# A change to a kernel

A Trainium2 kernel in raw Bass. Each change is traced through the code before it is run; then its result is given, and at the end why.

## The inputs

From the reference program:

~~~python
kernel_name = 'mk_conv_preact_d4_conv_nchw256_r4_1f32fe'
~~~

The reference program's inputs, by name, type and shape:

~~~text
x: float32 [16, 64, 16, 16]
L0_conv_pre_w: float32 [64, 64]
L0_conv_pre_b: float32 [64]
L0_conv_pre_gn_g: float32 [64]
L0_conv_pre_gn_b: float32 [64]
L0_conv_sp_w1: float32 [64, 16]
L0_conv_sp_b1: float32 [16]
L0_conv_sp_w2: float32 [16, 16]
L0_conv_sp_b2: float32 [16]
L0_conv_alpha_w: float32 [16, 24]
L0_conv_alpha_b: float32 [24]
L0_conv_mu_w: float32 [16, 24]
L0_conv_mu_b: float32 [24]
L0_conv_sigma_w: float32 [16, 24]
L0_conv_sigma_b: float32 [24]
L0_conv_mix_w: float32 [16, 24]
L0_conv_mix_b: float32 [24]
L0_conv_gate_w: float32 [16, 4]
L0_conv_gate_b: float32 [4]
L0_conv_post_w: float32 [64, 64]
L0_conv_post_b: float32 [64]
L0_conv_post_gn_g: float32 [64]
L0_conv_post_gn_b: float32 [64]
L1_conv_W_in: float32 [296, 64]
L1_conv_conv_w: float32 [160, 1, 3, 3]
L1_conv_conv_b: float32 [160]
L1_conv_dt_bias: float32 [8]
L1_conv_A_log: float32 [8]
L1_conv_D: float32 [8]
L1_conv_ln_g: float32 [128]
L1_conv_ln_b: float32 [128]
L1_conv_W_out: float32 [64, 128]
L2_conv_Wq: float32 [64, 64]
L2_conv_bq: float32 [64]
L2_conv_Wk: float32 [64, 64]
L2_conv_bk: float32 [64]
L2_conv_Wv: float32 [64, 64]
L2_conv_bv: float32 [64]
L2_conv_Wo: float32 [64, 64]
L2_conv_bo: float32 [64]
L3_conv_weight: float32 [64, 64, 3, 3]
L3_conv_bias: float32 [64]
L3_conv_off_w: float32 [18, 64, 3, 3]
L3_conv_off_b: float32 [18]
L3_conv_mask_w: float32 [9, 64, 3, 3]
L3_conv_mask_b: float32 [9]
~~~

## The kernel

This version passes the check below. Parts that the changes do not touch are left out, as marked.

~~~python
from contextlib import ExitStack
import numpy as np
import concourse.bass as bass
from concourse import mybir
F32 = mybir.dt.float32
BF16 = mybir.dt.bfloat16
ALU = mybir.AluOpType
ACT = mybir.ActivationFunctionType
AX = mybir.AxisListType
B, C, H, W = 16, 64, 16, 16
N = H * W
P = 128
NP = B // 2
EPS = 1e-5
G0, NB, S0 = 4, 6, 16
NPAR = 4 * NB + 1
DI, NH1, HD1, DS1 = 128, 8, 16, 16
HP, WP = H + 2, W + 2
W3 = 3
NH2, HD2 = 8, 8
NQ = B // 4
WEIGHED = (2, 3, 4, 5, 6, 7)
ONES_PAIR = 1.0019378662109375
def ds(start, size):
    return bass.ds(start, size)
def from_turn(n, first):
    return not isinstance(n, int) or n >= first
class Memory:
    semaphores = None
    def __init__(self, nc, name):
        self.nc, self.name, self.ctx = nc, name, ExitStack()
    def __enter__(self):
        self.ctx.__enter__()
        return self
    def __exit__(self, *a):
        return self.ctx.__exit__(*a)
    def sb(self, name, shape, dt=F32):
        return self.ctx.enter_context(self.nc.sbuf_tensor(f"{self.name}_{name}", shape, dt))
    def ps(self, name, shape, dt=F32):
        return self.ctx.enter_context(self.nc.psum_tensor(f"{self.name}_{name}", shape, dt))
    def sem(self, name):
        return Memory.semaphores.enter_context(self.nc.semaphore(f"{self.name}_{name}"))
    def sems(self, names):
        return [self.sem(n) for n in names.split()]
class Steps:
    def __init__(self, eng, sem, n=0):
        self.eng, self.sem, self.n = eng, sem, n
    def __call__(self, ins):
        ins.then_inc(self.sem, 1)
        self.n += 1
        self.eng.wait_ge(self.sem, self.n)
    def free(self, ins):
        ins.then_inc(self.sem, 1)
        self.n += 1
    def settle(self):
        self.eng.wait_ge(self.sem, self.n)
class NormSignals:
    def __init__(self, mem):
        self.own, self.stats_ready, self.mean_ready, self.sp_ready, self.spread_ready, self.var_ready, self.sd_ready = (
            mem.sems("norm_own norm_stats norm_mean norm_sp norm_spread norm_var norm_sd"))
        self.norms = self.own_steps = 0
        self.x_bn, self.x_stats = mem.sb("x_bn", [P, NP, 6]), mem.sem("x_stats")
class GroupNorm:
    def __init__(self, mem, signals, name, avg, mean, spread, of_x=0):
        self.signals = signals
        signals.norms += 1
        self.turn = signals.norms
        self.avg, self.mean, self.spread = avg, mean, spread
        self.of_x = of_x
        self.bn, self.mv = signals.x_bn if of_x else mem.sb(name + "_bn", [P, NP, 6]), mem.sb(name + "_mv", [P, NP, 2])
        self.d, self.sp, self.var, self.sd, self.scale, self.shift = (
            mem.sb(f"{name}_{n}", [P, NP]) for n in ("d", "sp", "var", "sd", "scale", "shift"))
    def vector(self, dve, source=None, bias=None, gamma=None, beta=None):
        on, turn = self.signals, self.turn
        step = Steps(dve, on.own, on.own_steps)
# ... lines 76 to 105 left out
    def tensor(self, pe):
        on, turn = self.signals, self.turn
        pe.wait_ge(on.stats_ready, turn)
        pe.matmul(self.mean, self.avg[:], self.mv[:, :, 0], start=True, stop=True).then_inc(on.mean_ready, 1)
        pe.wait_ge(on.sp_ready, turn)
        pe.matmul(self.spread, self.avg[:], self.var[:], start=True, stop=True).then_inc(on.spread_ready, 1)
    def scalar(self, act):
        on, turn = self.signals, self.turn
        act.wait_ge(on.var_ready, turn)
        act.activation(self.sd[:], self.sp[:], ACT.Sqrt).then_inc(on.sd_ready, 1)
# ... lines 116 to 130 left out
    def load(self, sp, layers):
        for layer in layers:
            for dst, src in self.loads[layer]:
                sp.dma_start(dst, src).then_inc(self.loaded[layer], 16)
    def wait(self, eng, layer):
        eng.wait_ge(self.loaded[layer], 16 * len(self.loads[layer]))
    def named(self, names):
        return [self.tile[n] for n in names.split()]
def layer0(nc, ins, signals, weights, x, avg2, stacks):
    with Memory(nc, "L0") as m:
# ... lines 141 to 160 left out
        (uu_ready, e_ready, poly_ready, t_ready, t_used, norm2_ready, out_ready, added, odd_added) = m.sems(
            "uu_ready e_ready poly_ready t_ready t_used norm2_ready out_ready added odd_added")
        with nc.Block() as block:
# ... lines 164 to 179 left out
            def _(sp):
                sp.dma_start(avg2[:], ins["avg2"]).then_inc(avg_in, 16)
                for h in range(2):
                    half = slice(4 * h, 4 * h + 4)
                    sp.dma_start(x[:, half], ins["x"].rearrange("(n e) c h w -> (e c) n (h w)", e=2)[:, half]).then_inc(x_in[h], 16)
                weights.load(sp, range(4))
            @block.vector
            def _(dve):
# ... lines 188 to 195 left out
                def y1_pair(p):
                    if p % 2 == 0:
                        dve.wait_ge(y1_ready, p // 2 + 1)
                    return y1[:, p, :]
# ... lines 200 to 234 left out
                with dve.Fori(0, NP // 2) as i:
                    for q in range(2):
# ... lines 237 to 241 left out
                        dve.wait_ge(poly_ready, NB * k + NB)
                        dve.wait_ge(e_ready, k + 1)
                        dve.wait_ge(t_used, k + 1)
                        dve.tensor_tensor(t[:, q], poly[:, q], ex[:, q], ALU.mult).then_inc(t_ready, 1)
                def y2_pair(p):
                    dve.wait_ge(t_used, (p | 1) + 3)
                    return y2[:, p, :]
# ... lines 249 to 285 left out
            def _(act):
# ... lines 287 to 292 left out
                act.wait_ge(s1_ready, 1)
                act.activation(h1[:], s1, ACT.Gelu_apprx_tanh, scale=1.0 / N, bias=b_s1[0:32, :]).then_inc(h1_ready, 1)
                act.wait_ge(s2_ready, 1)
                act.activation(h2[:], s2, ACT.Gelu_apprx_tanh, bias=b_s2[:]).then_inc(h2_ready, 1)
                act.wait_ge(exp_in, 1)
                act.activation(ealpha[:], alpha[:], ACT.Exp).then_inc(exp_out, 1)
                act.activation(esigma[:], sigma[:], ACT.Exp).then_inc(exp_out, 1)
                act.activation(mix[:], par[:, :, 3 * NB:4 * NB], ACT.Exp, scale=-1.0).then_inc(exp_out, 1)
                act.activation(gate[:], par[:, :, NPAR - 1], ACT.Exp, scale=-1.0).then_inc(exp_out, 1)
                act.wait_ge(exp_out, 4)
                act.activation(lnsigma[:], esigma[:], ACT.Ln, bias=1.0).then_inc(exp_out, 1)
                with act.Fori(0, NP // 4) as i:
                    for turn in range(4):
# ... lines 306 to 310 left out
                        act.wait_ge(uu_ready, NB * (k + 1))
                        act.activation(ex[:, q], uu[:, q], ACT.Exp, scale=-1.0).then_inc(e_ready, 1)
                gn_2.scalar(act)
                act.wait_ge(norm2_ready, 1)
# ... lines 315 to 317 left out
def pad_stack(pool, edge_ready, xpad, stack):
    pool.memset(xpad[:], 0.0).then_inc(edge_ready, 1)
    pool.wait_ge(edge_ready, 1)
    pool.memset(stack[C:P, :, H * WP + WP:HP * WP], 0.0).then_inc(edge_ready, 1)
def send_stack(eng, e, xpad_ready, stack_in, xpad, stack):
    for g in range(NQ):
        eng.wait_ge(xpad_ready, 2 * g + 2)
        src = xpad[:, 2 * g:2 * g + 2, :]
        dst = stack[:, 4 * g:4 * g + 4, :].rearrange("p (n e) s -> p n e s", e=2)
        eng.dma_start(dst[0:C, :, e, :], src[C * e:C * e + C]).then_inc(stack_in[g], 16)
        eng.dma_start(dst[C:P, :, e, 0:(HP - 1) * WP], src[C * e:C * e + C, :, WP:HP * WP]).then_inc(stack_in[g], 16)
def image(stack, b, n=1):
    return stack[:, ds(b, n), :].rearrange("p n (r c) -> p n r c", c=WP)
def tap(stack, b, g, n=1):
    r, c = (0, g) if g < 3 else (2, g - 3)
    return image(stack, b, n)[:, :, r:r + H, c:c + W]
class Stacks:
    def __init__(self, m):
        self.k_st, self.q_st = m.sb("k_st", [P, NQ, 4, 2, 2, N], BF16), m.sb("q_st", [P, NQ, 4, 2, 2, N], BF16)
        self.filled = m.sem("filled")
    def fill_q(self, pool, g):
        pool.memset(self.q_st[:, g].rearrange("p a b c n -> p (a b c n)").bitcast(F32), 0.0).then_inc(self.filled, 1)
    def fill_k(self, pool, g):
        pool.memset(self.k_st[:, g].rearrange("p a b c n -> p (a b c n)").bitcast(F32), ONES_PAIR).then_inc(self.filled, 1)
def layer1(nc, ins, signals, weights, x, avg2):
    with Memory(nc, "L1") as m:
        w_in, cw, w_z, w_dt, w_out, w_out2, ident, center, ones, quarter, vec = weights.named(
            "w_in conv_w w_z w_dt w_out w_out2 ident center ones quarter l1_vec")
# ... lines 346 to 364 left out
        with nc.Block() as block:
            @block.sync
            def _(sp):
                sp.wait_ge(edge_ready, 2)
                send_stack(sp, 0, xpad_ready, stack_in, xpad, stack)
            @block.gpsimd
            def _(pool):
                pad_stack(pool, edge_ready, xpad, stack)
                pool.wait_ge(edge_ready, 2)
                pool.memset(b_t[:], 0.0).then_inc(edge_ready, 1)
            @block.vector
            def _(dve):
# ... lines 377 to 404 left out
                def over_deviation(q):
                    dve.wait_ge(sd_ready, q + 1)
                    dve.reciprocal(sd[:], sd[:]).then_inc(scaled, 1)
                    dve.wait_ge(scaled, 2 * q + 1)
                    dve.tensor_tensor(sd[:], o[:], sd[:], ALU.mult).then_inc(scaled, 1)
                    dve.wait_ge(scaled, 2 * q + 2)
                def add(q):
                    x_quad = x[:, ds(2 * q, 2), :]
                    dve.scalar_tensor_tensor(out=x_quad, in0=sd[:], scalar=b_out[:], in1=x_quad, op0=ALU.add, op1=ALU.add).then_inc(added, 1)
                    dve.wait_ge(added, q + 1)
                    for h in range(2):
                        dve.bn_stats(signals.x_bn[:, ds(2 * q + h, 1), :].rearrange("p i s -> p (i s)"),
                                     x[:, ds(2 * q + h, 1), :].rearrange("p i s -> p (i s)")).then_inc(signals.x_stats, 1)
                def quad(q, first=False, last=False):
                    dve.tensor_copy(b_t[:, :, :, DS1:2 * DS1].rearrange("p h j k -> p (h j) k"),
                                    bt_all[:, ds(q, 1)].rearrange("p q h j k -> p (q h j) k")).then_inc(bt_copied, 1)
# ... lines 421 to 455 left out
            def _(act):
# ... lines 457 to 459 left out
                weights.wait(act, 1)
                act.activation(a_exp[:], vec[:, 6:7], ACT.Exp).then_inc(act_own, 1)
                act.wait_ge(dt_v, 1)
                act.activation(dt_e[:], dt_e[:], ACT.Exp).then_inc(dt_exp, 1)
                act.wait_ge(dt_exp, 1)
                act.wait_ge(act_own, 1)
# ... lines 466 to 468 left out
                def deviation(q):
                    act.wait_ge(o_copied, 2 * q + 4)
                    act.activation(sd[:], var[:], ACT.Sqrt).then_inc(sd_ready, 1)
                def quad(q, first):
                    act.wait_ge(conv_ready, 2 * q + 1)
                    act.wait_ge(y_ready, 2 * q + 2)
                    act.activation(xs[:], xs_ps[:], ACT.Silu, bias=vec[:, 0:1]).then_inc(acts_ready, 1)
                    act.wait_ge(conv_ready, 2 * q + 2)
                    act.activation(zs[:], z_ps[:], ACT.Silu).then_inc(acts_ready, 1)
                    if not first:
                        deviation(q - 1)
                    act.wait_ge(cen_y, q + 1)
                    act.activation(sq[:], t_y, ACT.Square).then_inc(sq_ready, 1)
# ... lines 482 to 487 left out
            def _(pe):
# ... lines 489 to 507 left out
                def conv_bc(q):
                    for g in range(6):
                        rows = slice(0, P if g < 3 else C)
                        for j in range(4):
                            mm = pe.matmul(z_ps[32 * j:32 * j + 32, q, :], w_tap[rows, g, DI:DI + 32], tap(stack[rows], 4 * q + j, g),
                                           start=(g == 0), stop=(g == 5))
                    return mm
                def proj_z(q):
                    for h in range(2):
                        rows = slice(C * h, C * h + C)
                        mm = pe.matmul(z_ps[:, 2 * h:2 * h + 2, :], w_z[rows], image(stack[rows], 4 * q + 2 * h, 2)[:, :, 1 - h:1 - h + H, 1:1 + W],
                                       start=True, stop=True)
                    mm.then_inc(conv_ready, 1)
# ... lines 521 to 570 left out
                for g in range(NQ):
                    for h in range(2):
                        mm = pe.transpose(t_ps[:, g // 2, 2 * (g % 2) + h, :], da[:, g, h * P:(h + 1) * P], ident[:])
                mm.then_inc(da_tps, 1)
                pe.wait_ge(cen_ready, 2)
                pe.wait_ge(bc_ready, 1)
                for g in range(NQ):
                    for h in range(2):
                        mm = pe.transpose(z_ps[:, g, h * P:(h + 1) * P], bc[:, g, h * P:(h + 1) * P], ident[:])
                mm.then_inc(bt_ready, 1)
                pe.wait_ge(y_ready, 2)
                proj_z(0)
                for q in range(NQ - 1):
                    quad(q, True)
                quad(NQ - 1, False)
def layer2(nc, ins, signals, weights, x, avg2, stacks):
    SLOTS = 8
    TOP = 6
    LOADS = 6 + 6
    LAG = 19
    place = lambda step: step + max(step - 2, 0) // 8
    turned_place = lambda n: 9 * n + 10
    place_of_turned = {turned_place(n): n for n in range(B)}
    step_at = {place(step): step for step in range(8 * B)}
    ROWS = range(-LAG, 8 * (B + 2))
    image_of = lambda c: 0 <= c < B
    with Memory(nc, "L2") as m:
        w_q, w_k, w_v, ident, w_o, b_v, vec = weights.named("w_q w_k w_v ident w_o b_v l2_vec")
        xn = m.sb("xn", [P, NP, N])
        parts = m.sb("parts", [P, 4, 2, 3, 2 * N], BF16)
        k_st, q_st = stacks.k_st, stacks.q_st
        v_all, v_x = m.sb("v_all", [P, NP, 2, 2, C]), m.sb("v_x", [P, 2, 2, NH2, 32])
        e = m.sb("e", [P, 8, 2 * N])
        full, rest = (e[:, 4 * k:4 * k + 4].rearrange("p (g s) n -> p g s n", s=2) for k in range(2))
        mx, m_neg, m_parts = m.sb("mx", [P, 2, 2, 8]), m.sb("m_neg", [8, 2, N]), m.sb("m_parts", [8, 2, 2, N], BF16)
        ctx, ctx_r, ctx_n, ctx_c = m.sb("ctx", [P, 2, 2, N]), m.sb("ctx_r", [P, 16]), m.sb("ctx_n", [P, 2, 2, 4 * HD2]), m.sb("ctx_c", [P, P])
        ring, ctx_ps, a_ps = m.ps("ring", [P, 6, 2 * N]), m.ps("ctx_ps", [P, 2 * N]), m.ps("a_ps", [P, 2 * N])
        k_bank = lambda g: [ring[:, 4], ring[:, 5], ctx_ps[:], a_ps[:]][g]
        gn = GroupNorm(m, signals, "gn", avg2, a_ps[:, 0:NP], ctx_ps[:, 0:NP], of_x=3)
        scratch = [nc.dram_tensor(f"L2_{n}_parts", (NQ, 3, 2, HD2, 4, 2, 2 * N), BF16, kind="Internal").ap() for n in "qk"]
        (own, xn_ready, q_ps_ready, k_ps_ready, full_ready, hi_ready, mid_ready, parts_ready, v_ps_ready, v_all_ready,
         pool_own) = m.sems("own xn_ready q_ps_ready k_ps_ready full_ready hi_ready mid_ready parts_ready v_ps_ready v_all_ready pool_own")
        stored = m.sems(" ".join(f"stored_{s}{g}" for g in range(NQ) for s in "qk"))
        stacked = m.sems("stacked0 stacked1 stacked2 stacked3")
        (max_ps, max_read, mx_turned, m_read, m_hi, m_ready, m_stacked, s_ready, e_ready, ev_done, ctx_ready, ctx_turned, ctx_normed, ctx_back,
         ctx_copied, o_ready, o_added, v_x_ready, norm_own, passed) = m.sems(
            "max_ps max_read mx_turned m_read m_hi m_ready m_stacked s_ready e_ready ev_done ctx_ready ctx_turned ctx_normed ctx_back "
            "ctx_copied o_ready o_added v_x_ready norm_own passed")
        def store_parts(eng, g):
            for s in range(2):
                eng.wait_ge(parts_ready, 2 * g + s + 1)
                for b in range(2):
                    dst = scratch[s][g].rearrange("t e d p b n -> b (e d p) t n")[b]
                    eng.dma_start(dst, parts[C * b:C * b + C, g, s]).then_inc(stored[2 * g + s], 16)
        def load_stacks(eng, g, s, slots=(0, 6)):
            eng.wait_ge(stacks.filled, 2 * g + 2)
            eng.wait_ge(stored[2 * g + s], 32)
            for slot, part in list(enumerate(((0, 0, 0, 1, 1, 2), (0, 1, 2, 0, 1, 0))[s]))[slots[0]:slots[1]]:
                src = scratch[s][g, part].rearrange("e d p b n -> (e d) (p b n)")
                dst = (q_st, k_st)[s][slot:P:SLOTS, g]
                eng.dma_start(dst.rearrange("r p b n s -> r (p b n s)"), src).then_inc(stacked[g], 16)
        with nc.Block() as block:
            @block.sync
            def _(sp):
                sp.sem_inc(m_stacked, 128)
                def send_maxima(i, j):
                    n, b = 4 * i + j, j % 2
                    sp.wait_ge(m_ready, n + 1)
                    sp.sem_inc(passed, 1)
                    for h in range(2):
                        for t in range(2):
                            row = C * h + SLOTS * t + TOP
                            dst = q_st[row:row + 1, ds(i, 1), :, b, j // 2, :].rearrange("t i p s -> t (i p) s")
                            sp.dma_start(dst, m_parts[4 * h:4 * h + 4, b, t, :]).then_inc(m_stacked, 16)
                    sp.wait_ge(m_stacked, 64 * n + 192)
                    sp.sem_inc(passed, 1)
# ... lines 647 to 654 left out
            def _(pool):
                pool.memset(v_x[:], 0.0).then_inc(pool_own, 1)
                pool.wait_ge(pool_own, 1)
                pool.memset(v_x[:, :, :, :, HD2:HD2 + 1], 1.0).then_inc(pool_own, 1)
                for g in range(NQ):
                    for s in range(2):
# ... lines 661 to 666 left out
                for n in range(B):
                    i, b = divmod(n, 2)
                    pool.wait_ge(m_read, n + 1)
                    pool.wait_ge(m_stacked, 64 * n + 64)
                    pool.tensor_copy(m_parts[:, b, 0], m_neg[:, b]).then_inc(m_hi, 1)
                    pool.wait_ge(m_hi, n + 1)
                    pool.tensor_tensor(m_parts[:, b, 1], m_neg[:, b], m_parts[:, b, 0], ALU.subtract).then_inc(m_ready, 1)
                    if n > 1:
                        pool.wait_ge(ev_done, 2 * n - 2)
                    pool.tensor_copy(v_x[:, b, :, :, 0:HD2],
                                     v_all[:, i, :, b, :].rearrange("p t (h d) -> p t h d", d=HD2)).then_inc(v_x_ready, 1)
                    if n < 6:
                        g, third = 2 + n // 3, n % 3
# ... lines 680 to 682 left out
            def _(dve):
                gn.vector(dve)
                for p in range(NP):
                    dve.tensor_scalar(xn[:, p, :], x[:, p, :], gn.scale[:, p:p + 1], gn.shift[:, p:p + 1],
                                      ALU.mult, ALU.add).then_inc(xn_ready, 1)
                step = Steps(dve, own)
                for g in range(NQ):
                    for s in range(2):
                        dve.wait_ge(hi_ready, 2 * g + s + 1)
                        if g > 1:
                            dve.wait_ge(parts_ready, 2 * g + s - 3)
                        step(dve.tensor_tensor(rest[:, g % 2, s], full[:, g % 2, s], parts[:, g, s, 0], ALU.subtract))
                        dve.tensor_copy(parts[:, g, s, 1], rest[:, g % 2, s]).then_inc(mid_ready, 1)
                for h in range(2):
                    dve.wait_ge(v_ps_ready, h + 1)
                    dve.tensor_tensor(v_all[:, 4 * h:4 * h + 4].rearrange("p n t e c -> p (n t) (e c)"),
                                      ring[:, 2 * h:2 * h + 2].rearrange("p a (t c) -> p (a t) c", c=P),
                                      b_v[:, :].unsqueeze(1).broadcast_to([P, 8, P]), ALU.add).then_inc(v_all_ready, 1)
                def largest(step):
                    n, k = divmod(step, 8)
                    if k == 0 and n > 1:
                        dve.wait_ge(mx_turned, n - 1)
                    dve.wait_ge(max_ps, step + 1)
                    head = 4 * (k % 2) + k // 2
                    dve.tensor_reduce(mx[:, n % 2, :, head], ring[:, place(step) % 3].rearrange("p (q s) -> p q s", q=2), AX.X, ALU.max).then_inc(max_read, 1)
                def normalize(n):
                    dve.wait_ge(ctx_turned, n + 1)
                    if n:
                        dve.wait_ge(ctx_back, n)
                    cols = a_ps[:, :].rearrange("p (g q j k) -> p (g q) j k", g=2, q=2, j=4)
                    dve.reciprocal(ctx_r[:].rearrange("p (a j) -> p a j", j=4), cols[:, :, :, HD2]).then_inc(norm_own, 1)
                    dve.wait_ge(norm_own, n + 1)
                    for q in range(2):
                        dve.tensor_tensor(ctx_n[:, q].rearrange("p g (j d) -> p g j d", d=HD2), cols[:, q::2, :, 0:HD2],
                                                 ctx_r[:].rearrange("p (g q j) -> p g q j", g=2, q=2)[:, :, q, :].unsqueeze(3).broadcast_to([P, 2, 4, HD2]),
                                                 ALU.mult).then_inc(ctx_normed, 1)
                def add(n):
                    i, b = divmod(n, 2)
                    half = slice(C * b, C * b + C)
                    dve.wait_ge(o_ready, n + 1)
                    dve.scalar_tensor_tensor(out=x[half, i, :], in0=a_ps[half, N:2 * N], scalar=vec[half, 2:3], in1=x[half, i, :],
                                             op0=ALU.add, op1=ALU.add).then_inc(o_added, 1)
                    if b == 1:
                        dve.wait_ge(o_added, n + 1)
                        dve.bn_stats(signals.x_bn[:, i, :], x[:, i, :]).then_inc(signals.x_stats, 1)
                for v in ROWS:
                    c, k = divmod(v, 8)
                    if v + LAG < 8 * B:
                        largest(v + LAG)
                    if k == 3 and image_of(c - 2):
                        add(c - 2)
                    if k == 5 and image_of(c - 1):
                        normalize(c - 1)
            @block.scalar
            def _(act):
                gn.scalar(act)
                weights.wait(act, 2)
                for g in range(NQ):
                    for s, src, ready in ((0, ring[:, g], q_ps_ready), (1, k_bank(g), k_ps_ready)):
                        act.wait_ge(ready, g + 1)
                        if g > 1:
                            act.wait_ge(mid_ready, 2 * g + s - 3)
                        act.activation(full[:, g % 2, s], src, ACT.Identity, bias=vec[:, s:s + 1]).then_inc(full_ready, 1)
                        act.wait_ge(full_ready, 2 * g + s + 1)
                        act.activation(parts[:, g, s, 0], src, ACT.Identity, bias=vec[:, s:s + 1]).then_inc(hi_ready, 1)
                for g in range(2):
                    load_stacks(act, g, 1)
                act.wait_ge(parts_ready, 2 * NQ)
                def exponents(v):
                    c, k = divmod(v, 8)
                    act.wait_ge(s_ready, v + 1)
                    if k % 4 == 0 and c:
                        act.wait_ge(ev_done, 2 * c - 1 + k // 4)
                    act.activation(e[:, k], ring[:, 3 + v % 3], ACT.Exp, scale=HD2 ** -0.5).then_inc(e_ready, 1)
                def take_maxima(n):
                    act.wait_ge(mx_turned, n + 1)
                    if n > 1:
                        act.wait_ge(m_ready, n - 1)
                    act.activation(m_neg[:, n % 2], ring[0:8, turned_place(n) % 3, 0:N], ACT.Copy, scale=-1.0).then_inc(m_read, 1)
                def take_turned(c):
                    act.wait_ge(ctx_back, c + 1)
                    if c:
                        act.wait_ge(o_ready, c)
                    act.activation(ctx_c[:], a_ps[:, 0:P], ACT.Copy).then_inc(ctx_copied, 1)
                def take_context(c):
                    act.wait_ge(ev_done, 2 * c + 2)
                    if c > 1:
                        act.wait_ge(ctx_turned, c - 1)
                    act.activation(ctx[:, c % 2].rearrange("p g n -> p (g n)"), ctx_ps[:], ACT.Copy).then_inc(ctx_ready, 1)
                for v in ROWS:
                    c, k = divmod(v, 8)
                    if 0 <= v < 8 * B:
                        exponents(v)
                    if k == 6 and image_of(c + 2):
                        take_maxima(c + 2)
                    if k == 1 and image_of(c - 2):
                        take_turned(c - 2)
                    if k == 2 and image_of(c - 1):
                        take_context(c - 1)
            @block.tensor
            def _(pe):
                gn.tensor(pe)
                weights.wait(pe, 2)
                for g in range(NQ):
                    pe.wait_ge(xn_ready, 2 * g + 2)
                    pe.matmul(ring[:, g], w_q[:], xn[:, 2 * g:2 * g + 2, :], start=True, stop=True).then_inc(q_ps_ready, 1)
                    pe.matmul(k_bank(g), w_k[:], xn[:, 2 * g:2 * g + 2, :], start=True, stop=True).then_inc(k_ps_ready, 1)
                for h in range(2):
                    pe.wait_ge(hi_ready, 4 * h + 4)
                    for p in range(4 * h, 4 * h + 4):
                        for t in range(2):
                            mm = pe.matmul(ring[:, p // 2, (2 * (p % 2) + t) * P:(2 * (p % 2) + t + 1) * P], xn[:, p, t * P:(t + 1) * P], w_v[:],
                                           start=True, stop=True)
                    mm.then_inc(v_ps_ready, 1)
                pe.wait_ge(v_all_ready, 2)
                pe.wait_ge(hi_ready, 2 * NQ)
                def rows_of(st, n, h, p):
                    g, j = divmod(n, 4)
                    return st[C * h:C * h + C, g, p, j % 2, j // 2, :]
                def bank_free(place):
                    if place - 3 in step_at:
                        pe.wait_ge(max_read, step_at[place - 3] + 1)
                    if place - 3 in place_of_turned:
                        pe.wait_ge(m_read, place_of_turned[place - 3] + 1)
                def largest(step):
                    n, k = divmod(step, 8)
                    h, p = k % 2, k // 2
                    if step % 32 == 0:
                        pe.wait_ge(stacked[step // 32], LOADS * 16)
                    bank_free(place(step))
                    for q in range(2):
                        mm = pe.matmul(ring[:, place(step) % 3, q * N:(q + 1) * N], rows_of(q_st, n, h, p)[:, q * P:(q + 1) * P], rows_of(k_st, n, h, p),
                                       start=True, stop=True)
                    mm.then_inc(max_ps, 1)
                def scores(v):
                    c, k = divmod(v, 8)
                    h, p = k % 2, k // 2
                    if k == 0:
                        pe.wait_ge(m_stacked, 64 * c + 192)
                    if v > 2:
                        pe.wait_ge(e_ready, v - 2)
                    for t in range(2):
                        mm = pe.matmul(ring[:, 3 + v % 3, t * N:(t + 1) * N], rows_of(k_st, c, h, p)[:, t * P:(t + 1) * P], rows_of(q_st, c, h, p),
                                       start=True, stop=True)
                    mm.then_inc(s_ready, 1)
                def turn_maxima(n):
                    pe.wait_ge(max_read, 8 * n + 8)
                    bank_free(turned_place(n))
                    for q in range(2):
                        mm = pe.transpose(ring[0:8, turned_place(n) % 3, q * P:(q + 1) * P], mx[:, n % 2, q, :], ident[:])
                    mm.then_inc(mx_turned, 1)
                def context(c, g, t):
                    if t == 0:
                        pe.wait_ge(e_ready, 8 * c + 4 * g + 4)
                        pe.wait_ge(v_x_ready, c + 1)
                        if c:
                            pe.wait_ge(ctx_ready, c)
                    for j in range(4):
                        mm = pe.matmul(ctx_ps[32 * j:32 * j + 32, g * N:(g + 1) * N], v_x[:, c % 2, t, 4 * g + j, :],
                                       e[:, 4 * g + j, t * N:(t + 1) * N], start=(t == 0), stop=(t == 1))
                    if t == 1:
                        mm.then_inc(ev_done, 1)
                def turn_context(c):
                    pe.wait_ge(ctx_ready, c + 1)
                    if c:
                        pe.wait_ge(o_added, c)
                    for four in range(2):
                        for q in range(2):
                            mm = pe.transpose(a_ps[:, (2 * four + q) * P:(2 * four + q + 1) * P], ctx[:, c % 2, four, q * P:(q + 1) * P], ident[:])
                    mm.then_inc(ctx_turned, 1)
                def turn_back(c):
                    pe.wait_ge(ctx_normed, 2 * c + 2)
                    pe.transpose(a_ps[:, 0:P], ctx_n[:].rearrange("p q g c -> p (q g c)"), ident[:]).then_inc(ctx_back, 1)
                def project(c):
                    pe.wait_ge(ctx_copied, c + 1)
                    half = slice(C * (c % 2), C * (c % 2) + C)
                    for q in range(2):
                        mm = pe.matmul(a_ps[half, N + q * P:N + (q + 1) * P], w_o[:, q, :], ctx_c[:], start=True, stop=True)
                    mm.then_inc(o_ready, 1)
                for v in ROWS:
                    c, k = divmod(v, 8)
                    if v + LAG < 8 * B:
                        largest(v + LAG)
                    if 0 <= v < 8 * B:
                        scores(v)
                    if k == 0 and image_of(c - 2):
                        turn_back(c - 2)
                    if k == 6 and image_of(c + 2):
                        turn_maxima(c + 2)
                    if k in (1, 2) and image_of(c - 1):
                        context(c - 1, 1, k - 1)
                    if k == 3 and image_of(c - 2):
                        project(c - 2)
                    if k == 5 and image_of(c - 1):
                        turn_context(c - 1)
                    if k in (6, 7) and image_of(c):
                        context(c, 0, k - 6)
def layer3(nc, ins, signals, weights, x, avg2):
    KK = 9
    TN = KK * N
    TW = KK * C // 3
    CH = 4
    THIRD = TN // 3
    with Memory(nc, "L3") as m:
# ... lines 887 to 895 left out
        row_ps, col_ps, acc = m.ps("row_ps", [P, 2, 2, 2 * N]), m.ps("col_ps", [P, 2, 2 * N]), m.ps("acc", [P, 2, 2 * N])
        off_ps = lambda g: row_ps[:, g // 2, g % 2, 0:N]
        gn = GroupNorm(m, signals, "gn", avg2, acc[:, 0, 0:NP], acc[:, 1, 0:NP], of_x=4)
        off_dram = nc.dram_tensor("L3_offsets", (B, 3 * KK, N), F32, kind="Internal").ap()
# ... lines 900 to 909 left out
            def weigh_hat(c, j):
                cut = slice(THIRD * j, THIRD * j + THIRD)
                eng.wait_ge(hat_ready, 3 * c + j + 1)
                eng.wait_ge(mask_in[j], 16 * c + 16)
                eng.tensor_tensor(hat[0:C, cut], hat[0:C, cut], mask[:, cut], ALU.mult).then_inc(masked, 1)
            def take_rest(c, j):
                cut = slice(THIRD * j, THIRD * j + THIRD)
                if from_turn(3 * c + j, 2):
                    eng.wait_ge(parts_ready, 3 * c + j - 1)
                eng.wait_ge(hi_ready, 3 * c + j + 1)
                eng.tensor_tensor(rest[:, j % 2], hat[:, cut], parts[:, 0, cut], ALU.subtract).then_inc(rest_ready, 1)
            def take_last(c, j):
                cut = slice(THIRD * j, THIRD * j + THIRD)
                eng.wait_ge(mid_ready, 3 * c + j + 1)
                eng.tensor_tensor(parts[:, 2, cut], rest[:, j % 2], parts[:, 1, cut], ALU.subtract).then_inc(parts_ready, 1)
            return ((weigh_hat, 0), (weigh_hat, 1), (take_rest, 0), (weigh_hat, 2), (take_rest, 1), (take_last, 0),
                    (take_rest, 2), (take_last, 1), (take_last, 2))
        with nc.Block() as block:
            @block.sync
            def _(sp):
# ... lines 930 to 932 left out
                def store_offsets(quads):
                    for j in range(4):
                        sp.dma_start(by_place[j, 0:2 * KK, quads], off[32 * j:32 * j + 2 * KK, quads]).then_inc(off_stored, 16)
                def store_masks(quads):
                    for j in range(4):
                        sp.dma_start(by_place[j, 2 * KK:, quads], sig[32 * j + 2 * KK:32 * j + 3 * KK, quads]).then_inc(mask_stored, 16)
                def load_positions(c, j):
                    taps = slice(KK * j // 3, KK * (j + 1) // 3)
                    for k in range(2):
                        src = off_dram[ds(CH * c, CH), KK * k:KK * k + KK][:, taps].rearrange("u r n -> u (r n)").unsqueeze(0).broadcast_to([H, CH, THIRD])
                        sp.dma_start(hat[C * k:C * k + C, THIRD * j:THIRD * j + THIRD], src).then_inc(hat_in[j], 16)
                def load_masks(c, j):
                    taps = slice(KK * j // 3, KK * (j + 1) // 3)
                    src = off_dram[ds(CH * c, CH), 2 * KK:][:, taps].rearrange("u r n -> u (r n)").unsqueeze(0).broadcast_to([H, CH, THIRD])
                    sp.dma_start(mask[:, THIRD * j:THIRD * j + THIRD], src).then_inc(mask_in[j], 16)
                def send_hats(b):
                    for k in range(2):
                        for e in range(2):
                            first = C * k + 2 * b + e
                            sp.dma_start(hats[C * k:C * k + 3 * H, b, e, :], parts[first:C * k + C:CH]).then_inc(hats_in[b], 16)
                def next_chunk(i, more):
                    sp.wait_ge(parts_ready, 3 * i + 6)
                    for b in range(2):
                        sp.wait_ge(s_used, KK * (2 * i + b) + 10)
                        send_hats(b)
                        if more and b == 0:
                            for j in range(3):
                                load_positions(i + 2, j)
                                load_masks(i + 2, j)
# ... lines 962 to 987 left out
            def _(pool):
                pad_stack(pool, edge_ready, xpad, stack)
                with pool.Fori(1, B // CH) as c:
                    for hat_step, j in hat_split(pool):
                        hat_step(c, j)
            @block.vector
            def _(dve):
# ... lines 995 to 1002 left out
                for n in range(2):
                    dve.tensor_scalar(xn[:, n, :], x[:, n, :], gn.scale[:, n:n + 1], gn.shift[:, n:n + 1], ALU.mult, ALU.add).then_inc(xn_ready, 1)
                def take_first_image(b, w, k):
                    dve.wait_ge(first_ready, w + 1)
                    dve.tensor_copy(t_sb[:, b, k // 3, ds(k % 3 * TW, TW)], acc[:, b, N:N + TW]).then_inc(first_read, 1)
# ... lines 1008 to 1013 left out
                def sample(n, t):
                    u, q = KK * n + t, (n + t) % 2
                    more = n < NP - 1
                    c = 8 + 15 * n + col_step(t - 2, more) if t > 1 else 7 + 15 * n if t or not n else 5 + 15 * n
                    if n == 0 and t == 0:
                        c = 6
                    dve.wait_ge(row_ready, u + 1)
                    dve.wait_ge(col_read, c + 1)
                    dve.wait_ge(s_used, u + 1)
                    dve.tensor_tensor(s[:, q], row_ps[:, q], cols[:, t % 3:t % 3 + 1].broadcast_to([P, 2, 2 * N]), ALU.mult).then_inc(s_ready, 1)
                def add(n):
                    dve.wait_ge(s_used, KK * n + KK + 2)
                    dve.scalar_tensor_tensor(out=x[:, n, :], in0=acc[:, n % 2, 0:N], scalar=vec[:, 2:3], in1=x[:, n, :],
                                             op0=ALU.add, op1=ALU.add).then_inc(added, 1)
# ... lines 1028 to 1038 left out
            def _(act):
# ... lines 1040 to 1047 left out
                def take_distance(c, j):
                    cut = slice(THIRD * j, THIRD * j + THIRD)
                    act.wait_ge(hat_in[j], 32 * c + 32)
                    act.activation(hat[:, cut], hat[:, cut], ACT.Abs, bias=vec[:, 1:2]).then_inc(dist_ready, 1)
                def make_hat(c, j):
                    cut = slice(THIRD * j, THIRD * j + THIRD)
                    act.wait_ge(dist_ready, 3 * c + j + 1)
                    act.activation(hat[:, cut], hat[:, cut], ACT.Relu, bias=1.0, scale=-1.0).then_inc(hat_ready, 1)
                def take_first(c, j):
                    cut = slice(THIRD * j, THIRD * j + THIRD)
                    act.wait_ge(masked, 3 * c + j + 1)
                    if from_turn(c, 1):
                        for b in range(2):
                            act.wait_ge(hats_in[b], 64 * c)
                    act.activation(parts[:, 0, cut], hat[:, cut], ACT.Copy).then_inc(hi_ready, 1)
                def take_second(c, j):
                    cut = slice(THIRD * j, THIRD * j + THIRD)
                    act.wait_ge(rest_ready, 3 * c + j + 1)
                    act.activation(parts[:, 1, cut], rest[:, j % 2], ACT.Copy).then_inc(mid_ready, 1)
                def take_cols(v, c):
                    act.wait_ge(col_ready, c + 1)
                    if v > 2:
                        act.wait_ge(s_ready, v)
                    act.activation(cols[:, v % 3], col_ps[:, c % 2], ACT.Copy).then_inc(col_read, 1)
                def take_t(b, c, k):
                    act.wait_ge(col_ready, c + 1)
                    act.activation(t_sb[:, b, k // 3, ds(KK * C + k % 3 * TW, TW)], col_ps[:, c % 2, 0:TW], ACT.Copy).then_inc(col_read, 1)
                def norm(n):
                    act.wait_ge(col_ready, 15 * n - 23)
                    act.activation(xn[:, n % 2, :], x[:, n, :], ACT.Identity, scale=gn.scale[:, n:n + 1], bias=gn.shift[:, n:n + 1]).then_inc(xn_ready, 1)
                hat_steps = ((take_distance, 0), (make_hat, 0), (take_distance, 1), (make_hat, 1), (take_first, 0), (take_distance, 2),
                             (make_hat, 2), (take_first, 1), (take_second, 0), (take_first, 2), (take_second, 1), (take_second, 2))
# ... lines 1080 to 1114 left out
                def weigh(b, w, c, k):
                    if from_turn(w, 1):
                        pe.wait_ge(first_read, w)
                    if from_turn(c, 2):
                        pe.wait_ge(col_read, c - 1)
                    for e, out in ((0, acc[:, b, N:N + TW]), (1, col_ps[:, c % 2, 0:TW])):
                        rows = slice(C * e, C * e + C)
                        mm = pe.matmul(out, xn[rows, b, k // 3 * P:(k // 3 + 1) * P], w_all[rows, k % 3 * TW:(k % 3 + 1) * TW],
                                       start=True, stop=True)
                        mm.then_inc((first_ready, col_ready)[e], 1)
                def spread_rows(v):
                    n, t = divmod(v, KK)
                    pe.wait_ge(s_ready, v + 1)
                    for h in range(2):
                        mm = pe.matmul(row_ps[:, v % 2, h], sel[0:3 * H, h], hats[0:3 * H, n % 2, :, t * N:(t + 1) * N], start=True, stop=True)
                    mm.then_inc(row_ready, 1)
                def spread_cols(v, c):
                    n, t = divmod(v, KK)
                    if t == 0 and n:
                        pe.wait_ge(hats_in[n % 2], 64 * (n // 2 + 1))
                    pe.wait_ge(col_read, c - 1)
                    pe.matmul(col_ps[:, c % 2], sel[C:C + 3 * H, 2], hats[C:C + 3 * H, n % 2, :, t * N:(t + 1) * N],
                              start=True, stop=True).then_inc(col_ready, 1)
                def samples(n, b, t):
                    u, q = KK * n + t, (b + t) % 2
                    pe.wait_ge(s_ready, u + 3)
                    if t == 0:
                        pe.wait_ge(added, n + 1)
                        pe.wait_ge(col_read, 15 * n + 7 if n else 6)
                        pe.wait_ge(first_read, 6 * n + 6)
                    for h in range(2):
                        for e in range(2):
                            mm = pe.matmul(acc[C * e:C * e + C, b, 0:N], t_sb[:, b, h, (KK * e + t) * C:(KK * e + t + 1) * C],
                                           s[:, q, h, e * N:(e + 1) * N], start=(t == 0 and h == 0), stop=(t == KK - 1 and h == 1))
                    mm.then_inc(s_used, 1)
# ... lines 1150 to 1173 left out
def col_step(t, more):
    return t + sum(w < t for w in WEIGHED) if more else t
# ... lines 1176 to 1193 left out
            def _(sp):
                sp.dma_start(out.rearrange("(n e) c h w -> (e c) n (h w)", e=2), x[:]).then_inc(x_out, 16)
                sp.wait_ge(x_out, 16)
def two_blocks(a):
    r, c = a.shape
    out = np.zeros((2 * r, 2 * c), a.dtype)
    out[:r, :c], out[r:, c:] = a, a
    return out
def lay_out(a):
# ... lines 1203 to 1209 left out
    t["l0_vec"] = np.stack([np.tile(a["L0_conv_" + n], 2) for n in names], 1)
    t["w_s1"] = two_blocks(a["L0_conv_sp_w1"])
    t["b_s1"] = np.tile(a["L0_conv_sp_b1"], 2)[:, None]
    t["w_s2"] = np.tile(two_blocks(a["L0_conv_sp_w2"]), (1, G0))
    t["b_s2"] = np.tile(a["L0_conv_sp_b2"], 2 * G0)[:, None]
# ... lines 1215 to 1223 left out
    t["w_z"] = np.tile(w[:, :DI], (2, 1))
    t["w_in"] = np.tile(w[:, DI:2 * DI + 2 * DS1], (2, 1))
    t["w_dt"] = np.concatenate([np.pad(w[:, 2 * DI + 2 * DS1:], ((0, 0), (0, 32 - NH1))), none[:, :32]])
    t["w_out"], t["w_out2"] = a["L1_conv_W_out"].T, np.tile(a["L1_conv_W_out"].T, (1, 2))
# ... lines 1228 to 1231 left out
    heads = lambda v: np.tile(np.pad(v, (0, 32 - NH1)), 4)
    cb = a["L1_conv_conv_b"]
    t["l1_vec"] = np.stack([cb[:DI], np.tile(cb[DI:], 4), np.repeat(a["L1_conv_D"], HD1), a["L1_conv_ln_g"], a["L1_conv_ln_b"],
# ... lines 1235 to 1239 left out
    t["b_v"] = np.tile(a["L2_conv_bv"], (P, 2))
    t["l2_vec"] = np.stack([np.tile(v, 2) for v in (a["L2_conv_bq"][order], a["L2_conv_bk"][order], a["L2_conv_bo"])], 1)
# ... lines 1242 to 1246 left out
    t["w_all"] = np.tile(a["L3_conv_weight"].transpose(1, 2, 3, 0).reshape(C, -1), (2, 1))
    bias = np.concatenate([a["L3_conv_off_b"][0::2], a["L3_conv_off_b"][1::2], a["L3_conv_mask_b"]])
    t["l3_vec"] = np.stack([np.tile(np.pad(bias, (0, 32 - 27)), 4), -(part % C // 4).astype(f), np.tile(a["L3_conv_bias"], 2)], 1)
# ... lines 1250 to 1260 left out
    t["b_par"] = np.tile(np.repeat(b, 16, 0), (2, 1))
    return t
def kernel(**inputs):
# ... lines 1264 to 1267 left out
    for name, a in lay_out({k: np.asarray(v) for k, v in inputs.items()}).items():
        a = np.ascontiguousarray(a)
        arrays[f"in_{name}"] = a
        ins[name] = nc.dram_tensor(f"in_{name}", a.shape, mybir.dt.from_np(a.dtype), kind="ExternalInput").ap()
    out = nc.dram_tensor("out_x", (B, C, H, W), F32, kind="ExternalOutput").ap()
# ... lines 1273 to 1276 left out
~~~

## The check

Each version is built for the chip and then run in the instruction-level simulator with its race detector on. The run must end, and the outputs must be finite and agree with the reference within bounds. A version can fail by a data race, a semaphore race, a deadlock, NaN or inf, wrong values, a read of memory that it has not written, or a refusal by the build. The simulator fills memory that was never written with NaN and refuses most reads of bytes that still belong to an earlier tile.

## Change 1, to the kernel above

~~~diff
--- before.py
+++ after.py
@@ -587,11 +587,7 @@
     SLOTS = 8
     TOP = 6
     LOADS = 6 + 6
-    LAG = 19
-    place = lambda step: step + max(step - 2, 0) // 8
-    turned_place = lambda n: 9 * n + 10
-    place_of_turned = {turned_place(n): n for n in range(B)}
-    step_at = {place(step): step for step in range(8 * B)}
+    LAG = 23
     ROWS = range(-LAG, 8 * (B + 2))
     image_of = lambda c: 0 <= c < B
     with Memory(nc, "L2") as m:
@@ -700,11 +696,12 @@
                                       b_v[:, :].unsqueeze(1).broadcast_to([P, 8, P]), ALU.add).then_inc(v_all_ready, 1)
                 def largest(step):
                     n, k = divmod(step, 8)
-                    if k == 0 and n > 1:
+                    if k == 1 and n > 1:
                         dve.wait_ge(mx_turned, n - 1)
-                    dve.wait_ge(max_ps, step + 1)
-                    head = 4 * (k % 2) + k // 2
-                    dve.tensor_reduce(mx[:, n % 2, :, head], ring[:, place(step) % 3].rearrange("p (q s) -> p q s", q=2), AX.X, ALU.max).then_inc(max_read, 1)
+                    dve.wait_ge(max_ps, step // 2 + 1)
+                    first = (step - 1) % 4
+                    dve.tensor_reduce(mx[:, n % 2, :, k // 2::4].rearrange("p q h -> p h q"),
+                                      ring[:, first:first + 2].rearrange("p h (q s) -> p h q s", q=2), AX.X, ALU.max).then_inc(max_read, 1)
                 def normalize(n):
                     dve.wait_ge(ctx_turned, n + 1)
                     if n:
@@ -727,7 +724,7 @@
                         dve.bn_stats(signals.x_bn[:, i, :], x[:, i, :]).then_inc(signals.x_stats, 1)
                 for v in ROWS:
                     c, k = divmod(v, 8)
-                    if v + LAG < 8 * B:
+                    if v + LAG < 8 * B and (v + LAG) % 2:
                         largest(v + LAG)
                     if k == 3 and image_of(c - 2):
                         add(c - 2)
@@ -753,12 +750,12 @@
                     act.wait_ge(s_ready, v + 1)
                     if k % 4 == 0 and c:
                         act.wait_ge(ev_done, 2 * c - 1 + k // 4)
-                    act.activation(e[:, k], ring[:, 3 + v % 3], ACT.Exp, scale=HD2 ** -0.5).then_inc(e_ready, 1)
+                    act.activation(e[:, k], ring[:, 4 + v % 2], ACT.Exp, scale=HD2 ** -0.5).then_inc(e_ready, 1)
                 def take_maxima(n):
                     act.wait_ge(mx_turned, n + 1)
                     if n > 1:
                         act.wait_ge(m_ready, n - 1)
-                    act.activation(m_neg[:, n % 2], ring[0:8, turned_place(n) % 3, 0:N], ACT.Copy, scale=-1.0).then_inc(m_read, 1)
+                    act.activation(m_neg[:, n % 2], ctx_ps[0:8, 0:N], ACT.Copy, scale=-1.0).then_inc(m_read, 1)
                 def take_turned(c):
                     act.wait_ge(ctx_back, c + 1)
                     if c:
@@ -773,7 +770,7 @@
                     c, k = divmod(v, 8)
                     if 0 <= v < 8 * B:
                         exponents(v)
-                    if k == 6 and image_of(c + 2):
+                    if k == 4 and image_of(c + 2):
                         take_maxima(c + 2)
                     if k == 1 and image_of(c - 2):
                         take_turned(c - 2)
@@ -799,42 +796,44 @@
                 def rows_of(st, n, h, p):
                     g, j = divmod(n, 4)
                     return st[C * h:C * h + C, g, p, j % 2, j // 2, :]
-                def bank_free(place):
-                    if place - 3 in step_at:
-                        pe.wait_ge(max_read, step_at[place - 3] + 1)
-                    if place - 3 in place_of_turned:
-                        pe.wait_ge(m_read, place_of_turned[place - 3] + 1)
                 def largest(step):
                     n, k = divmod(step, 8)
                     h, p = k % 2, k // 2
                     if step % 32 == 0:
                         pe.wait_ge(stacked[step // 32], LOADS * 16)
-                    bank_free(place(step))
+                    if step > 3:
+                        pe.wait_ge(max_read, (step - 4) // 2 + 1)
                     for q in range(2):
-                        mm = pe.matmul(ring[:, place(step) % 3, q * N:(q + 1) * N], rows_of(q_st, n, h, p)[:, q * P:(q + 1) * P], rows_of(k_st, n, h, p),
+                        mm = pe.matmul(ring[:, step % 4, q * N:(q + 1) * N], rows_of(q_st, n, h, p)[:, q * P:(q + 1) * P], rows_of(k_st, n, h, p),
                                        start=True, stop=True)
-                    mm.then_inc(max_ps, 1)
+                    if step % 2:
+                        mm.then_inc(max_ps, 1)
                 def scores(v):
                     c, k = divmod(v, 8)
                     h, p = k % 2, k // 2
                     if k == 0:
                         pe.wait_ge(m_stacked, 64 * c + 192)
-                    if v > 2:
-                        pe.wait_ge(e_ready, v - 2)
+                    if v > 1:
+                        pe.wait_ge(e_ready, v - 1)
                     for t in range(2):
-                        mm = pe.matmul(ring[:, 3 + v % 3, t * N:(t + 1) * N], rows_of(k_st, c, h, p)[:, t * P:(t + 1) * P], rows_of(q_st, c, h, p),
+                        mm = pe.matmul(ring[:, 4 + v % 2, t * N:(t + 1) * N], rows_of(k_st, c, h, p)[:, t * P:(t + 1) * P], rows_of(q_st, c, h, p),
                                        start=True, stop=True)
                     mm.then_inc(s_ready, 1)
                 def turn_maxima(n):
-                    pe.wait_ge(max_read, 8 * n + 8)
-                    bank_free(turned_place(n))
+                    pe.wait_ge(max_read, 4 * n + 4)
+                    if n in (1, 2):
+                        pe.wait_ge(m_read, n)
+                    if n > 2:
+                        pe.wait_ge(ctx_ready, n - 2)
                     for q in range(2):
-                        mm = pe.transpose(ring[0:8, turned_place(n) % 3, q * P:(q + 1) * P], mx[:, n % 2, q, :], ident[:])
+                        mm = pe.transpose(ctx_ps[0:8, q * P:(q + 1) * P], mx[:, n % 2, q, :], ident[:])
                     mm.then_inc(mx_turned, 1)
                 def context(c, g, t):
                     if t == 0:
                         pe.wait_ge(e_ready, 8 * c + 4 * g + 4)
                         pe.wait_ge(v_x_ready, c + 1)
+                        if g == 0 and c + 2 < B:
+                            pe.wait_ge(m_read, c + 3)
                         if c:
                             pe.wait_ge(ctx_ready, c)
                     for j in range(4):
@@ -867,7 +866,7 @@
                         scores(v)
                     if k == 0 and image_of(c - 2):
                         turn_back(c - 2)
-                    if k == 6 and image_of(c + 2):
+                    if k == 4 and image_of(c + 2):
                         turn_maxima(c + 2)
                     if k in (1, 2) and image_of(c - 1):
                         context(c - 1, 1, k - 1)
~~~

### Trace

1. The diff, hunk by hunk.
 - Layer 2 constants: LAG goes from 19 to 23; `place`, `turned_place`, `place_of_turned` and `step_at` go.
 - DVE `largest`: one reduction per two steps over banks `first:first+2` of `ring`; output `mx[:, n%2, :, k//2::4]`; waits on `max_ps`, `mx_turned`.
 - DVE loop: `largest` only for odd steps.
 - ACT: `exponents` reads bank `4 + v % 2`; `take_maxima` reads `ctx_ps[0:8, 0:N]`, at k == 4.
 - PE: `bank_free` goes; `largest` writes bank `step % 4`, waits on `max_read`, increments `max_ps` on odd steps; `scores` uses banks 4 and 5 with `e_ready`; `turn_maxima` writes `ctx_ps`, waiting on `m_read` or `ctx_ready`; `context` gains a wait on `m_read`; `turn_maxima` moves to k == 4.

2. Removed names. Every printed use of `place(`, `turned_place` and `bank_free` in layer 2 is replaced. Some sync and pool lines (647-654, 661-666, 680-682) are left out; nothing printed points to them using these names.

3. Shapes of the new reduction. `ring[:, first:first + 2].rearrange("p h (q s) -> p h q s", q=2)` is [128, 2, 2, 256]; reduction over X gives [128, 2, 2] in (h, q). The output `mx[:, n%2, :, k//2::4]` is [128, q=2, h=2], turned to (h, q). For k=1 the heads are 0 and 4; for k=7 they are 3 and 7. The old formula `4 * (k % 2) + k // 2` gives 0 for k=0, 4 for k=1, 3 for k=6, 7 for k=7. They agree. One read across two banks is legal: the Trainium skill's advanced details page says trn2 can read several PSUM banks with one instruction.

4. Bank pairing and counts. Step 1: `first` = 0; step 3: 2; step 5: 0; step 127: 126 % 4 = 2. PE puts steps 0 to 3 in banks 0 to 3, so pairs match. `max_ps` rises on odd steps: step 1 gives 1, and DVE waits for 1//2+1 = 1; step 127 gives 64 and the wait is 64. The even matmul has no increment of its own; is it covered? The tensor engine page says matmuls complete in program order, so the odd one's increment covers it.

5. Reuse of banks 0 to 3. `max_read, (step - 4) // 2 + 1`: step 4 waits for 1 (steps 0 and 1 read), step 5 for 1, step 6 for 2, step 127 for 62 (steps 122, 123 read; bank 3 held step 123). Correct. The first four steps have no such wait; the earlier tenants are q and v. `pe.wait_ge(v_all_ready, 2)` and `pe.wait_ge(hi_ready, 2 * NQ)` cover both readers.

6. Row tiles. Steps with h = 0 take banks 0 and 2, h = 1 takes 1 and 3; scores likewise take 4 for h = 0 and 5 for h = 1. So 64-row matmuls from different row groups never meet in one bank.

7. Score banks. `scores(v)` writes bank 4 + v%2 after `e_ready, v - 1`, meaning exponents 0 to v-2 are done; v-2 is the previous tenant. v = 0 and 1 follow the `hi_ready` wait, which covers k in banks 4 and 5. `exponents(v)` waits for `s_ready` v+1. Closed.

8. Reuse of `mx`. DVE at k == 1, n > 1 waits `mx_turned` n-1, so image n-2 is turned before its half is written. k = 1 is now the first reduction of an image, so the moved wait covers all four. `turn_maxima(n)` waits `max_read` 4n+4, the four reductions of each image through n.

9. Does the shared `ctx_ps` bank race? The PE order is: row 8c+4 `turn_maxima(c+2)`, rows 8c+6 and 8c+7 `context(c, 0, ·)`, rows 8c+9 and 8c+10 `context(c, 1, ·)`, row 8c+12 `turn_maxima(c+3)`.
 - n=0 at row -12: the k tenant was read by `hi_ready` 8, and the norm's use is earlier still.
 - n=1 at row -4 waits `m_read` 1; n=2 at row 4 waits `m_read` 2: the previous maxima are read.
 - context(0, 0, 0) at row 6 waits `m_read` 3: maxima 2 are read.
 - n=3 at row 12 waits `ctx_ready` 1: context 0 is copied.
 - n=15 at row 108 waits `ctx_ready` 13: context 12 is copied. context(13) waits `m_read` 16; c=14 and 15 have no maxima pending.
 ACT's reads therefore never overlap a PE write of that bank.

10. Accumulation bits. The PSUM page says a start matmul clears a bank's bits on the quadrants it writes. Could the transposes break an open group? `context(c, g, 0)` and `(c, g, 1)` sit in adjacent rows k=6,7 or 1,2; `turn_maxima` is at k=4, never between. The group for g=0 ends before g=1 starts. `context` then overwrites partitions 0-7, columns 0-255, so no maxima stay in what `take_context` copies.

11. Deadlock, steady image c. PE row 8c+4: `scores` needs exponents(8c+2); `turn_maxima(c+2)` needs `max_read` 4c+12, i.e. step 8c+23, which DVE reaches at row 8c, and `ctx_ready` c from ACT row 8c+2. That ACT copy needs `ev_done` 2c from PE row 8c+2. All are earlier rows. ACT row 8c+4: exponents(8c+4) needs `ev_done` 2c, then `take_maxima(c+2)` needs `mx_turned` c+3 from PE row 8c+4 and `m_ready` c+1. PE row 8c+6 then waits for `m_read` c+3, from ACT row 8c+4, whose inputs PE issued at row 8c+4. No cycle.

12. The tight two-deep score ring: PE row 8c+6 waits `e_ready` 8c+5, ACT row 8c+4. PE row 8c+5 `turn_context(c-1)` needs `ctx_ready` c and `o_added` c-1, from ACT row 8c+2 and DVE row 8c+3. DVE `normalize(c-1)` at row 8c+5 has passed steps only through 8c+27, and PE row 8c+5's `largest(8c+28)` needs only step 8c+25. Closed.

13. Pool and sync chain. `m_ready` for image c needs the pool past v_x of c-1, which waits `ev_done` 2c-4, from PE row 8(c-2)+2. `scores` at row 8c wants `m_stacked` 64c+192, after `take_maxima(c)` at ACT row 8c-12. The new placement leaves more room than a row. The larger LAG wants `stacked[2]` at row 64-23 = 41; pool image 2 waits only on `ev_done` 2, PE row 10. `stacked[3]` is wanted at row 73; pool image 5 waits on `ev_done` 8, row 34. The load lines there are partly left out.

14. Maxima written into `q_st` while `largest` reads those rows: the store for image n waits `m_ready` n+1, which descends from `m_read`, `mx_turned` and `max_read` 4n+4, so every matmul of image n on those rows has finished. Closed.

15. Edges of the loop. Row -23 gives c=-3, k=1, step 0; row -12 is c=-2, k=4, `turn_maxima(0)`, with steps through 11 issued. Row -20 has c+2 = -1 and is skipped. The last step, 127, falls at row 104, an even row, so DVE takes it; image 15's turn at row 108 wants 64 reads, which is the total.

16. Weighing. No fault stands. The riskiest new access is the transpose into `ctx_ps[0:8, ...]`, shared with the context sums; `pe.wait_ge(ctx_ready, n - 2)` closes it on one side and `pe.wait_ge(m_read, c + 3)` on the other. The forecast is a pass, with small doubt left to the omitted sync and pool lines.

Verdict before the run: it passes the check (chance of passing: 92 in 100).

### Result

The version passed the check. It also gave the right result on a Trainium2 chip.

## Why change 1 passed

A near version failed with a data race:

~~~text
PsumBankConflict: PSUM bank conflict (core 0): PE WRITE(L2_ctx_ps) and the earlier Activation READ(L2_ctx_ps) both use PSUM bank 6, partitions 0-31, and nothing orders them: the earlier instruction is Activation instruction #141 and engine PE is only synchronized with Activation instructions through #128.
Prior Instruction I-2376 : ACT Activation wait:S[L2_mx_turned]>=1 out=[dt.float32@L2_m_neg_set:[[512, 8], [1, 256]]] in=[dt.float32@L2_ctx_ps_set:[[512, 8], [1, 256]], 0, -1, 0] func=ActivationFunctionType.Copy  update:S[L2_m_read]++1
[cut]
~~~

From that version to this one:

~~~diff
--- before.py
+++ after.py
@@ -822,4 +822,6 @@
                 def turn_maxima(n):
                     pe.wait_ge(max_read, 4 * n + 4)
+                    if n in (1, 2):
+                        pe.wait_ge(m_read, n)
                     if n > 2:
                         pe.wait_ge(ctx_ready, n - 2)
~~~

The riskiest spot is `ctx_ps`, which now holds both the turned maxima and the context sums. ACT reads the maxima from `ctx_ps[0:8, 0:N]`, and the next PE write to that bank must come after that read.

For images 1 and 2, `pe.wait_ge(m_read, n)` in `turn_maxima` orders the two. The near version lacks exactly this line. Its message names an ACT read of `L2_ctx_ps` behind `L2_mx_turned` at least 1, which fits `take_maxima(0)`, against an unordered PE write in PSUM bank 6, partitions 0-31. The PE write is not named; it is likely the transpose of `turn_maxima(1)`. In the near version that call waits on `max_read` 8, a count raised by DVE, which has not waited for that ACT read, so it says nothing about that read.

From n = 3 the order comes from elsewhere. `context(n-3, 0, 0)` has already waited for `m_read` n through `pe.wait_ge(m_read, c + 3)`, and `pe.wait_ge(ctx_ready, n - 2)` covers the copy of that context.

The deciding rule, in the message and the Trainium skill's PSUM page, is that a PE write and an ACT access to one bank and quadrant must be ordered. The page says hardware does not arbitrate. The near version on a chip is not run.

The trace in hindsight. The forecast was right. Step 9 decided it: it lists the `m_read` 1 and `m_read` 2 waits for images 1 and 2 and the `ctx_ready` wait from 3 on, and the near version's message shows that leaving out the first pair races.

One false detail, harmless: step 13 says "pool image 2 waits only on `ev_done` 2". That image also waits on `m_read` 3 and `m_stacked` 192, the initial 128 plus 64 for image 0.

Step 13 also rests partly on left-out pool and sync lines for the loads of `stacked[2]` and `stacked[3]`, and step 2 on left-out lines for the removed names. The pass settles both doubts for the build and the simulator. The chip run gave the right result as well.

To carry over. When a change moves a result into a PSUM bank shared with another use, check that each PE write to it is ordered, directly or through another engine, after the read of the previous tenant, taking the first trips separately, since the steady-state wait may not yet apply there.
